# Two-layer conditioned mixer: ternary weights, then NF4 weights with LoRA

A Trainium2 kernel in raw Bass, and a series of changes to it. Each change is traced through the code, then its result is given.

The kernel sends 16 tiles of 128 rows through two layers, 32 steps in all, with semaphores between five hand-written queues. The sync engine loads tiles, mixing tables and weight codes; the tensor engine transposes each tile (`turn_x`), multiplies it by the layer's weights (`main`) and applies the token's mixing table (`mix`). The scalar engine writes rounded high parts and the vector engine mostly the remainders, so that each product is a sum of high and low terms; Pool adds bias and finishes dequantized weights. While layer 0 runs on the ternary `T0`, sixteen pieces of layer 1's NF4 weights (the last finished in step 16) are built through straight lines, maxima, a scale and a LoRA product in `wT`, then split into `Wh` and `Wl`. The buffers `acc`, `z`, `xT`, `wT`, `line`, `ys` and `q_raw` are reused from step to step, and counted waits such as `s_acc`, `s_res` and `s_Wl`, together with each queue's own order, govern that reuse.

## The inputs

The reference program's inputs, by name, type and shape:

~~~text
x: float32 [32, 64, 1024]
itok_B_0_15: int32 [32]
L0_cond_weights: float32 [16, 64, 64]
L0_ffn_w: float32 [1024, 1024]
L0_ffn_b: float32 [1024]
L1_cond_weights: float32 [16, 64, 64]
L1_ffn_q_weight: int32 [1024, 1024]
L1_ffn_q_scale: float32 [16384]
L1_ffn_bias: float32 [1024]
L1_ffn_lora_A: float32 [8, 1024]
L1_ffn_lora_B: float32 [1024, 8]
~~~

## The kernel

This version passes the check below.

~~~python
from contextlib import ExitStack
import numpy as np
import concourse.bass as bass
from concourse import mybir
F32 = mybir.dt.float32
F32R = mybir.dt.float32r
I32 = mybir.dt.int32
I8 = mybir.dt.int8
ALU = mybir.AluOpType
ACT = mybir.ActivationFunctionType
P = 128
BANK = 512
THRESHOLD = 0.05
LORA_SCALING = 32.0 / 8.0
NF4_LEVELS = [-1.0, -0.6961928009986877, -0.5250730514526367, -0.39491748809814453,
              -0.28444138169288635, -0.18477343022823334, -0.09105003625154495, 0.0,
              0.07958029955625534, 0.16093020141124725, 0.24611230194568634, 0.33791524171829224,
              0.44070982933044434, 0.5626170039176941, 0.7229568362236023, 1.0]
NF4_ZERO = 7
def line_through(a, level_a, b, level_b):
    f = np.float32
    want = (f(level_a), f(level_b))
    def near(v):
        up = down = f(v)
        yield up
        for _ in range(200):
            up, down = np.nextafter(up, f(9)), np.nextafter(down, f(-9))
            yield up
            yield down
    for slope in near((float(level_b) - float(level_a)) / (b - a)):
        for offset in near(float(level_a) - a * float(slope)):
            if all(f(q * float(slope) + float(offset)) == w for q, w in zip((a, b), want)):
                return float(slope), float(offset)
    raise ValueError("no such line")
def nf4_lines():
    lv = [np.float32(x) for x in NF4_LEVELS]
    z = NF4_ZERO
    above = [line_through(k, lv[z + k], k + 1, lv[z + k + 1]) for k in (1, 3, 5, 7)]
    below = [line_through(-k, -lv[z - k], -k - 1, -lv[z - k - 1]) for k in (1, 3, 5)]
    below.append((-0.5, 1.0 - 0.5 * z))
    for q in range(16):
        d = q - z
        up = max(0.0, *(np.float32(d * s + o) for s, o in above))
        down = max(0.0, *(np.float32(d * s + o) for s, o in below))
        assert np.float32(up) - np.float32(down) == lv[q]
    return above, below
def build(nc, x, itok, mix0, w0, b0, mix1, q_weight, q_scale, b1, lora_a, lora_b, out):
    B, C, T = x.shape
    NCOND = mix0.shape[0]
    G = q_scale.shape[0] * 64 // T // T * (T // 64)
    R = lora_a.shape[0]
    NT = B * C // P
    KB = T // P
    NH = T // BANK
    HB = KB // NH
    ND = KB * NH
    GH = G // NH
    NL = 4
    NC = NL - 1
    LR = 2
    assert C * 2 == P and NH == 2 and ND == NT and G == 16 and R == 8
    above, below = nf4_lines()
    x_v = x.rearrange("(t s) c f -> t (s c) f", s=2)
    out_v = out.rearrange("(t s) c f -> t (s c) f", s=2)
    w0_v = w0.rearrange("(k p) o -> k p o", p=P)
    q_v = q_weight.rearrange("(o p) (h i) -> o h p i", p=P, h=NH)
    scale_v = q_scale.rearrange("(o p g) -> p o g", p=P, g=G)
    lora_b_v = lora_b.rearrange("(o p) r -> p o r", p=P)
    with ExitStack() as ctx:
        def sb(name, shape, dt):
            return ctx.enter_context(nc.sbuf_tensor(name, shape, dt))
        def ps(name, shape):
            return ctx.enter_context(nc.psum_tensor(name, shape, F32))
        def sem(name):
            return ctx.enter_context(nc.semaphore(name))
        X = sb("X", [P, NT, T], F32)
        xin = sb("xin", [P, 2, T], F32)
        T0 = sb("T0", [P, KB, T], F32R)
        Wh = sb("Wh", [P, KB, T], F32R)
        Wl = sb("Wl", [P, KB, T], F32R)
        hh = sb("hh", [P, 2, KB, P], F32R)
        hl = sb("hl", [P, 2, KB, P], F32R)
        ys = sb("ys", [P, BANK], F32)
        yh = sb("yh", [P, NH, BANK], F32R)
        yl = sb("yl", [P, NH, BANK], F32R)
        col_scale = sb("col_scale", [P, T], F32)
        bias = sb("bias", [P, T], F32)
        mix_raw = sb("mix_raw", [P, P], F32)
        mix_h = sb("mix_h", [P, 2, P], F32R)
        mix_l = sb("mix_l", [P, 2, P], F32R)
        loraA = sb("loraA", [P, T], F32R)
        loraB = sb("loraB", [P, T], F32R)
        scales = sb("scales", [P, KB, G], F32)
        ident = sb("ident", [P, P], F32)
        q_raw = sb("q_raw", [P, BANK], I32)
        q_mid = sb("q_mid", [P, 2, BANK], I8)
        side_p = sb("side_p", [P, 2, BANK], F32)
        side_n = sb("side_n", [P, BANK], F32)
        tok = sb("tok", [1, B], I32)
        def w_raw(k):
            return X[:, NT - KB + k, :]
        ones = X[:, 7, 0:P]
        a_raw = X[:, 6, :]
        b_wide = X[:, 5, :].rearrange("p (o r) -> p o r", o=KB)
        b_raw = X[:, 4, 0:KB * R].rearrange("p (o r) -> p o r", o=KB)
        xT = [ps(f"xT{h}", [P, HB, P]) for h in range(NH)]
        acc = [ps(f"acc{n}", [P, BANK]) for n in range(NH)]
        z = ps("z", [P, BANK])
        wT = ps("wT", [P, HB, P])
        line = [ps(f"line{j}", [P, BANK]) for j in range(LR)]
        wT_flat = wT[:, :, :].rearrange("p b c -> p (b c)")
        xT_flat = xT[1][:, :, :].rearrange("p b c -> p (b c)")
        z_last = [z[:, :], xT[0][:, :, :].rearrange("p b c -> p (b c)"), xT_flat]
        NP = 2
        PART = BANK // NP
        acc_part = [acc[1][:, 0:PART], line[0][:, 0:PART]]
        z_part = [z[:, 0:PART], wT_flat[:, 0:PART]]
        col_sum = [wT_flat, xT_flat]
        s_tok = sem("s_tok")
        s_xin = [sem(f"s_xin{k}") for k in range(2)]
        s_win = [sem(f"s_win{k}") for k in range(KB)]
        s_mixin = sem("s_mixin")
        s_b0 = sem("s_b0")
        s_b1 = sem("s_b1")
        s_scales = sem("s_scales")
        s_ain = sem("s_ain")
        s_bin = sem("s_bin")
        s_qin = sem("s_qin")
        s_out = sem("s_out")
        s_zero = sem("s_zero")
        s_ident = sem("s_ident")
        s_fill = sem("s_fill")
        s_settled = sem("s_settled")
        s_xb = sem("s_xb")
        s_xT = sem("s_xT")
        s_hh = sem("s_hh")
        s_hl = sem("s_hl")
        s_acc = sem("s_acc")
        s_ys = sem("s_ys")
        s_yh = sem("s_yh")
        s_ylt0 = sem("s_ylt0")
        s_yl0 = sem("s_yl0")
        s_yl1 = sem("s_yl1")
        s_mixh = sem("s_mixh")
        s_mixl = sem("s_mixl")
        s_z = sem("s_z")
        s_zs = sem("s_zs")
        s_res = sem("s_res")
        s_neg = sem("s_neg")
        s_T0 = sem("s_T0")
        s_sign = sem("s_sign")
        s_abs = sem("s_abs")
        s_abs2 = sem("s_abs2")
        s_sum = sem("s_sum")
        s_colsum = sem("s_colsum")
        s_colscale = sem("s_colscale")
        s_ah = sem("s_ah")
        s_al = sem("s_al")
        s_b4 = sem("s_b4")
        s_bT = sem("s_bT")
        s_loraB = sem("s_loraB")
        s_qmid = sem("s_qmid")
        s_line = sem("s_line")
        s_max = sem("s_max")
        s_lev = sem("s_lev")
        s_wn = sem("s_wn")
        s_wT = sem("s_wT")
        s_Wh = sem("s_Wh")
        s_Wl = sem("s_Wl")
        LAST = 2 * NT - 1
        abs_order = [k ^ 1 for k in range(KB)]
        def need(eng, s, v):
            if not isinstance(v, int) or v > 0:
                eng.wait_ge(s, v)
        def tile_of(g, layer):
            return X[:, bass.ds(g - layer * NT, 1), :].rearrange("p a f -> p (a f)")
        def half_of(g, layer, n):
            return tile_of(g, layer)[:, n * BANK:(n + 1) * BANK]
        def exists(g):
            return not isinstance(g, int) or 0 <= g <= LAST
        def layer_of(g, layer):
            return g // NT if isinstance(g, int) else layer
        def has_piece(d, layer):
            return 0 <= d < ND if isinstance(d, int) else layer == 0
        def steps(eng, one, loop, start=None, last=None):
            for layer in range(2):
                first = layer * NT
                if start and layer == 0:
                    start()
                else:
                    one(first, 0, layer)
                    one(first + 1, 1, layer)
                with eng.Fori(first // 2 + 1, (first + NT) // 2 - 1) as i:
                    loop["i"] = i
                    for parity in range(2):
                        one(2 * i + parity, parity, layer)
                one(first + NT - 2, 0, layer)
                if last and layer == 1:
                    last()
                else:
                    one(first + NT - 1, 1, layer)
        def half_index(g, off, parity, loop):
            if isinstance(g, int):
                return (g + off) // 2
            return loop["i"] + (parity + off) // 2
        block = ctx.enter_context(nc.Block())
        @block.sync
        def _(sp):
            loop = {}
            def load_x(g, parity, layer):
                need(sp, s_xT, NH * (g - 1))
                need(sp, s_xb, g - 1)
                if layer == 0:
                    src = x_v[bass.ds(g, 1)].rearrange("a p f -> p (a f)")
                else:
                    sp.wait_ge(s_res, NH * (g - NT + 1))
                    src = tile_of(g, layer)
                sp.dma_start(xin[:, parity, :], src).then_inc(s_xin[parity], 16)
            def load_mix(g, layer):
                need(sp, s_mixl, g)
                table = mix1 if layer else mix0
                for s in range(2):
                    c = sp.value_load(tok[0:1, bass.ds(2 * (g - layer * NT) + s, 1)],
                                      min_val=0, max_val=NCOND - 1)
                    sp.dma_start(mix_raw[s * C:(s + 1) * C, s * C:(s + 1) * C],
                                 table[bass.ds(c, 1)].rearrange("a c d -> c (a d)")
                                 ).then_inc(s_mixin, 16)
            def load_q(d, o, parity):
                need(sp, s_qmid, d)
                sp.dma_start(q_raw[:, :], q_v[bass.ds(o, 1), parity].rearrange("a p i -> p (a i)")
                             ).then_inc(s_qin, 16)
            def store(g):
                sp.wait_ge(s_res, NH * (g + 1))
                sp.dma_start(out_v[bass.ds(g - NT, 1)].rearrange("a p f -> p (a f)"),
                             tile_of(g, 1)).then_inc(s_out, 16)
            load_x(0, 0, 0)
            for k in range(KB):
                sp.dma_start(w_raw(k), w0_v[k]).then_inc(s_win[k], 16)
                if k == 1:
                    sp.dma_start(tok[:, :], itok.rearrange("(a b) -> a b", a=1)).then_inc(s_tok, 16)
            load_x(1, 1, 0)
            load_q(0, 0, 0)
            sp.wait_ge(s_tok, 16)
            sp.wait_ge(s_fill, 4)
            load_mix(0, 0)
            for r in range(4):
                sp.dma_start(a_raw[32 * r:32 * r + R, :], lora_a).then_inc(s_ain, 16)
            sp.dma_start(scales[:, :, :], scale_v).then_inc(s_scales, 16)
            def one(g, parity, layer):
                if exists(g + 2):
                    load_x(g + 2, parity, layer_of(g + 2, layer))
                if layer == 0 and isinstance(g, int) and g == NT - 2:
                    sp.wait_ge(s_xb, NT)
                    sp.dma_start(bias[:, :], b1.rearrange("(a f) -> a f", a=1).to_broadcast([P, T])
                                 ).then_inc(s_b1, 16)
                if exists(g + 1):
                    load_mix(g + 1, layer_of(g + 1, layer))
                if layer == 0 and not (isinstance(g, int) and g + 1 >= ND):
                    load_q(g + 1, half_index(g, 1, parity, loop), 1 - parity)
                if layer == 1 and not (isinstance(g, int) and g - 2 < NT):
                    store(g - 2)
            steps(sp, one, loop)
            store(LAST - 1)
            done = 0
            for j, width in enumerate([BANK] + [PART] * NP):
                sp.wait_ge(s_res, NH * LAST + 1 + j)
                sp.dma_start(out_v[NT - 1][:, done:done + width],
                             tile_of(LAST, 1)[:, done:done + width]).then_inc(s_out, 16)
                done += width
            sp.wait_ge(s_out, 16 * (NT + NP))
        @block.gpsimd
        def _(pool):
            loop = {}
            def settle():
                pool.sem_inc(s_settled, 1)
            def add_bias(g, parity, layer):
                pool.wait_ge(s_xin[parity], 16 * ((g // 2 if isinstance(g, int) else loop["gi"])
                                                  + 1))
                if isinstance(g, int) and g == 0:
                    pool.wait_ge(s_b0, 16)
                if isinstance(g, int) and g == NT:
                    pool.wait_ge(s_b1, 16)
                settle()
                pool.tensor_tensor(tile_of(g, layer), xin[:, parity, :], bias[:, :], ALU.add
                                   ).then_inc(s_xb, 1)
            def low_y(g, n):
                pool.wait_ge(s_yh, NH * g + n + 1)
                settle()
                pool.tensor_tensor(yl[:, n, :], ys[:, :], yh[:, n, :].bitcast(F32), ALU.subtract
                                   ).then_inc(s_yl0, 1)
            def weight(d, parity, o):
                lev = side_p[:, parity, :]
                pool.wait_ge(s_max, 2 * NC * (d + 1))
                settle()
                pool.tensor_tensor(lev, lev, side_n[:, :], ALU.subtract).then_inc(s_lev, 1)
                pool.wait_ge(s_lev, d + 1)
                settle()
                sc = scales[:, bass.ds(o, 1), parity * GH:(parity + 1) * GH].rearrange(
                    "p a g -> p (a g)").unsqueeze(2).to_broadcast([P, GH, BANK // GH])
                lev3 = lev.rearrange("p (g i) -> p g i", g=GH)
                pool.tensor_tensor(lev3, lev3, sc, ALU.mult).then_inc(s_wn, 1)
            pool.memset(ident[:, :], 0.0).then_inc(s_zero, 1)
            pool.wait_ge(s_zero, 1)
            pool.affine_select(out=ident[:, :], in_=ident[:, :], compare_op=ALU.not_equal, fill=1.0,
                               base=0, pattern=[[-1, P]], channel_multiplier=1).then_inc(s_ident, 1)
            add_bias(0, 0, 0)
            for j in range(1, KB - 1):
                pool.wait_ge(s_abs, j + 1)
                if j == KB - 2:
                    pool.wait_ge(s_abs2, 1)
                if j == 1:
                    pool.tensor_tensor(col_scale[:, :], w_raw(abs_order[0]), w_raw(abs_order[1]),
                                       ALU.add).then_inc(s_sum, 1)
                else:
                    pool.wait_ge(s_sum, j - 1)
                    pool.tensor_tensor(col_scale[:, :], col_scale[:, :], w_raw(abs_order[j]),
                                       ALU.add).then_inc(s_sum, 1)
            pool.wait_ge(s_scales, 16)
            def one(g, parity, layer):
                if exists(g + 1):
                    loop["gi"] = half_index(g, 1, parity, loop)
                    add_bias(g + 1, 1 - parity, layer_of(g + 1, layer))
                if isinstance(g, int) and g == 0:
                    pool.wait_ge(s_xb, 2)
                    pool.wait_ge(s_ah, 1)
                    pool.tensor_tensor(loraA[64:P, :], a_raw[64:P, :], loraA[64:P, :].bitcast(F32),
                                       ALU.subtract).then_inc(s_al, 1)
                    pool.wait_ge(s_al, 1)
                if layer == 0:
                    if not (isinstance(g, int) and g == 0):
                        low_y(g, 0)
                    weight(g, parity, half_index(g, 0, parity, loop))
                    if not (isinstance(g, int) and g == 0):
                        low_y(g, 1)
            steps(pool, one, loop)
        @block.scalar
        def _(act):
            loop = {}
            def high_x(g, parity):
                for h in range(NH):
                    act.wait_ge(s_xT, NH * g + h + 1)
                    if h == 0:
                        need(act, s_acc, NH * (g - 1))
                    act.activation(hh[:, parity, h * HB:(h + 1) * HB, :], xT[h][:, :, :], ACT.Copy
                                   ).then_inc(s_hh, 1)
            def high_mix(g, parity):
                act.wait_ge(s_mixin, 32 * (g + 1))
                need(act, s_z, NH * (g - 1))
                act.activation(mix_h[:, parity, :], mix_raw[:, :], ACT.Copy).then_inc(s_mixh, 1)
            def high_y(g, n, layer):
                m = NH * g + n
                need(act, s_z, m - 1)
                if layer == 0 and not (isinstance(g, int) and g == 0):
                    act.wait_ge(s_ys, m - NH + 1)
                    src = ys[:, :]
                else:
                    act.wait_ge(s_acc, m + 1)
                    src = acc[n][:, :]
                act.activation(yh[:, n, :], src, ACT.Copy).then_inc(s_yh, 1)
            def lines(d, parity, start, stop):
                if start == 0:
                    act.wait_ge(s_qin, 16 * (d + 1))
                    need(act, s_line, 2 * NL * (d - 1))
                    act.activation(q_mid[:, parity, :], q_raw[:, :], ACT.Copy,
                                   bias=-float(NF4_ZERO)).then_inc(s_qmid, 1)
                    act.wait_ge(s_qmid, d + 1)
                for number in range(start, stop):
                    side, j = divmod(number, NL)
                    slope, offset = (above, below)[side][j]
                    if j == 0 and side == 0:
                        need(act, s_wT, d - 1)
                        dst = side_p[:, parity, :]
                    elif j == 0:
                        need(act, s_lev, d)
                        dst = side_n[:, :]
                    else:
                        c = NC * side + j - 1
                        need(act, s_max, 2 * NC * d + c - LR + 1)
                        if isinstance(d, int) and d == 0:
                            act.wait_ge(s_loraB, NH)
                        dst = line[c % LR][:, :]
                    act.activation(dst, q_mid[:, parity, :], ACT.Copy, scale=slope, bias=offset
                                   ).then_inc(s_line, 1)
            def high_w(d, parity, o):
                act.wait_ge(s_wT, d + 1)
                act.activation(Wh[:, parity * HB:(parity + 1) * HB, bass.ds(o * P, P)], wT[:, :, :],
                               ACT.Copy).then_inc(s_Wh, 1)
            act.dma_start(b_raw, lora_b_v).then_inc(s_bin, 16)
            act.dma_start(bias[:, :], b0.rearrange("(a f) -> a f", a=1).to_broadcast([P, T])
                          ).then_inc(s_b0, 16)
            high_x(0, 0)
            for k in abs_order:
                if k % 2:
                    act.wait_ge(s_win[k], 16)
                    act.activation(T0[:, k, :], w_raw(k), ACT.Sign).then_inc(s_sign, 1)
                    act.wait_ge(s_sign, k // 2 + 1)
                else:
                    act.wait_ge(s_T0, k + 1)
                act.activation(w_raw(k), w_raw(k), ACT.Abs).then_inc(s_abs, 1)
                if k == KB - 1:
                    high_x(1, 1)
            def start():
                for n in range(NH):
                    high_y(0, n, 0)
                high_x(2, 0)
                high_mix(0, 0)
                for h in range(NH):
                    act.wait_ge(s_bT, h + 1)
                    act.activation(loraB[:, h * BANK:(h + 1) * BANK], line[h][:, :], ACT.Copy
                                   ).then_inc(s_loraB, 1)
                lines(0, 0, 0, 3)
                act.wait_ge(s_ain, 64)
                act.activation(loraA[:, :], a_raw, ACT.Copy).then_inc(s_ah, 1)
                lines(0, 0, 3, 6)
                for n in range(NH):
                    act.wait_ge(s_colsum, n + 1)
                    act.activation(col_scale[:, n * BANK:(n + 1) * BANK], col_sum[n], ACT.Copy,
                                   scale=1.0 / T).then_inc(s_colscale, 1)
                lines(0, 0, 6, 8)
                high_mix(1, 1)
                lines(1, 1, 0, 1)
                high_y(1, 0, 0)
                lines(1, 1, 1, 6)
                high_w(0, 0, 0)
                lines(1, 1, 6, 8)
                high_y(1, 1, 0)
            def one(g, parity, layer):
                if exists(g + 1):
                    high_x(g + 1, 1 - parity)
                high_mix(g, parity)
                if layer == 0:
                    lines(g, parity, 0, 4)
                high_y(g, 0, layer)
                if layer == 0:
                    lines(g, parity, 4, 6)
                if has_piece(g - 1, layer):
                    high_w(g - 1, 1 - parity, half_index(g, -1, parity, loop))
                if layer == 0:
                    lines(g, parity, 6, 8)
                high_y(g, 1, layer)
            def last():
                high_mix(LAST, LAST % 2)
                high_y(LAST, 0, 1)
                for q in range(NP):
                    act.wait_ge(s_acc, NH * LAST + 2 + q)
                    act.wait_ge(s_z, NH * LAST)
                    act.activation(yh[:, 1, q * PART:(q + 1) * PART], acc_part[q], ACT.Copy
                                   ).then_inc(s_yh, 1)
            steps(act, one, loop, start, last)
        @block.vector
        def _(dve):
            loop = {}
            def low_mix(g, parity):
                dve.wait_ge(s_mixh, g + 1)
                dve.tensor_tensor(mix_l[:, parity, :], mix_raw[:, :],
                                  mix_h[:, parity, :].bitcast(F32), ALU.subtract
                                  ).then_inc(s_mixl, 1)
            def low_x(g, parity):
                for h in range(NH):
                    dve.wait_ge(s_hh, NH * g + h + 1)
                    blocks = slice(h * HB, (h + 1) * HB)
                    dve.tensor_tensor(hl[:, parity, blocks, :], xT[h][:, :, :],
                                      hh[:, parity, blocks, :].bitcast(F32), ALU.subtract
                                      ).then_inc(s_hl, 1)
            def leave_y(g, n, layer):
                m = NH * g + n
                if isinstance(g, int) and g == 0:
                    dve.wait_ge(s_yh, n + 1)
                    dve.tensor_tensor(yl[:, n, :], acc[n][:, :], yh[:, n, :].bitcast(F32),
                                      ALU.subtract).then_inc(s_ylt0, 1)
                elif layer == 0:
                    dve.wait_ge(s_acc, m + 1)
                    need(dve, s_yl0, m - NH)
                    if isinstance(g, int) and g == 1:
                        dve.wait_ge(s_colscale, n + 1)
                    dve.tensor_tensor(ys[:, :], acc[n][:, :],
                                      col_scale[:, n * BANK:(n + 1) * BANK], ALU.mult
                                      ).then_inc(s_ys, 1)
                else:
                    dve.wait_ge(s_yh, m + 1)
                    dve.tensor_tensor(yl[:, n, :], acc[n][:, :], yh[:, n, :].bitcast(F32),
                                      ALU.subtract).then_inc(s_yl1, 1)
            def result(g, n, layer, bank=z[:, :]):
                dve.wait_ge(s_z, NH * g + n + 1)
                dve.wait_ge(s_xb, g + 1)
                t = half_of(g, layer, n)
                dve.tensor_tensor(t, t, bank, ALU.add).then_inc(s_res, 1)
            def scale_z(n):
                dve.wait_ge(s_z, n + 1)
                dve.wait_ge(s_colscale, n + 1)
                dve.tensor_tensor(z[:, :], z[:, :], col_scale[:, n * BANK:(n + 1) * BANK],
                                  ALU.mult).then_inc(s_zs, 1)
                dve.wait_ge(s_zs, n + 1)
            def maxima(d, parity, start, stop):
                for c in range(start, stop):
                    side, j = divmod(c, NC)
                    dst = side_n[:, :] if side else side_p[:, parity, :]
                    dve.wait_ge(s_line, 2 * NL * d + NL * side + j + 2)
                    if j == 0:
                        ins = dve.scalar_tensor_tensor(dst, dst, 0.0, line[c % LR][:, :],
                                                       ALU.max, ALU.max)
                    else:
                        dve.wait_ge(s_max, 2 * NC * d + c)
                        ins = dve.tensor_tensor(dst, dst, line[c % LR][:, :], ALU.max)
                    ins.then_inc(s_max, 1)
            def low_w(d, parity, o):
                dve.wait_ge(s_Wh, d + 1)
                part = (slice(None), slice(parity * HB, (parity + 1) * HB), bass.ds(o * P, P))
                dve.tensor_tensor(Wl[part], wT[:, :, :], Wh[part].bitcast(F32), ALU.subtract
                                  ).then_inc(s_Wl, 1)
            for where, value in ((X[:, 5, :], 0.0), (mix_raw[:, :], 0.0), (ones, 1.0),
                                 (a_raw, 0.0)):
                dve.memset(where, value).then_inc(s_fill, 1)
            dve.wait_ge(s_bin, 16)
            dve.wait_ge(s_fill, 1)
            dve.tensor_scalar(b_raw, b_raw, LORA_SCALING, None, ALU.mult).then_inc(s_b4, 1)
            dve.wait_ge(s_b4, 1)
            for c in (0, 64):
                dve.tensor_copy(b_wide[:, :, c:c + R].bitcast(F32R), b_raw).then_inc(s_b4, 1)
            dve.wait_ge(s_b4, 3)
            for c in (32, 96):
                dve.tensor_tensor(b_wide[:, :, c:c + R], b_raw, b_wide[:, :, 0:R],
                                  ALU.subtract).then_inc(s_b4, 1)
            for k in range(KB):
                if k % 2:
                    dve.wait_ge(s_abs, k)
                    dve.scalar_tensor_tensor(T0[:, k, :], w_raw(k), THRESHOLD,
                                             T0[:, k, :].bitcast(F32), ALU.is_ge, ALU.mult
                                             ).then_inc(s_T0, 1)
                else:
                    dve.wait_ge(s_win[k], 16)
                    dve.tensor_scalar(T0[:, k, :], w_raw(k), -THRESHOLD, None, ALU.is_le
                                      ).then_inc(s_neg, 1)
                    dve.wait_ge(s_neg, k // 2 + 1)
                    dve.scalar_tensor_tensor(T0[:, k, :], w_raw(k), THRESHOLD,
                                             T0[:, k, :].bitcast(F32), ALU.is_ge, ALU.subtract
                                             ).then_inc(s_T0, 1)
                if k == 0:
                    low_x(0, 0)
            low_x(1, 1)
            def start():
                for n in range(NH):
                    leave_y(0, n, 0)
                dve.wait_ge(s_abs, KB)
                dve.tensor_tensor(w_raw(abs_order[-2]), w_raw(abs_order[-2]),
                                  w_raw(abs_order[-1]), ALU.add).then_inc(s_abs2, 1)
                low_x(2, 0)
                low_mix(0, 0)
                maxima(0, 0, 0, 4)
                leave_y(1, 0, 0)
                maxima(0, 0, 4, 6)
                scale_z(0)
                result(0, 0, 0)
                low_mix(1, 1)
                maxima(1, 1, 0, 4)
                low_w(0, 0, 0)
                maxima(1, 1, 4, 6)
                leave_y(1, 1, 0)
                scale_z(1)
            def one(g, parity, layer):
                if exists(g - 2):
                    result(g - 2, 1, layer_of(g - 2, layer))
                if exists(g + 1):
                    low_x(g + 1, 1 - parity)
                low_mix(g, parity)
                if layer == 0:
                    maxima(g, parity, 0, 1)
                leave_y(g, 0, layer)
                if layer == 0:
                    maxima(g, parity, 1, 2)
                if exists(g - 1):
                    result(g - 1, 0, layer_of(g - 1, layer))
                if layer == 0:
                    maxima(g, parity, 2, 4)
                if has_piece(g - 1, layer):
                    low_w(g - 1, 1 - parity, half_index(g, -1, parity, loop))
                if layer == 0:
                    maxima(g, parity, 4, 6)
                leave_y(g, 1, layer)
            def low_part(q):
                dve.wait_ge(s_yh, NH * LAST + 2 + q)
                cols = slice(q * PART, (q + 1) * PART)
                dve.tensor_tensor(yl[:, 1, cols], acc_part[q], yh[:, 1, cols].bitcast(F32),
                                  ALU.subtract).then_inc(s_yl1, 1)
            def result_part(q):
                dve.wait_ge(s_z, NH * LAST + 2 + q)
                t = half_of(LAST, 1, 1)[:, q * PART:(q + 1) * PART]
                dve.tensor_tensor(t, t, z_part[q], ALU.add).then_inc(s_res, 1)
            def last():
                result(LAST - 2, 1, 1)
                low_mix(LAST, LAST % 2)
                leave_y(LAST, 0, 1)
                result(LAST - 1, 0, 1, z_last[0])
                result(LAST - 1, 1, 1, z_last[1])
                low_part(0)
                result(LAST, 0, 1, z_last[2])
                low_part(1)
                result_part(0)
                result_part(1)
            steps(dve, one, loop, start, last)
        @block.tensor
        def _(pe):
            loop = {}
            def turn_x(g, parity):
                pe.wait_ge(s_xin[parity], 16 * ((g // 2 if isinstance(g, int) else loop["gi"]) + 1))
                need(pe, s_hl, NH * g)
                for k in range(KB):
                    mm = pe.transpose(xT[k // HB][:, k % HB, :], xin[:, parity, k * P:(k + 1) * P],
                                      ident[:, :])
                    if k % HB == HB - 1:
                        mm.then_inc(s_xT, 1)
            def main(g, n, parity, layer, bank=None, cols=None):
                bank = acc[n][:, :] if bank is None else bank
                cols = slice(n * BANK, (n + 1) * BANK) if cols is None else cols
                before = layer_of(g - 1, layer)
                if isinstance(g, int) and g == 1:
                    pe.wait_ge(s_ylt0, n + 1)
                elif before == 0:
                    pe.wait_ge(s_ys, NH * (g - 2) + n + 1)
                else:
                    pe.wait_ge(s_yl1, NH * (g - 1 - NT) + n + 1)
                if n == 0:
                    pe.wait_ge(s_hl, NH * (g + 1))
                if layer == 0:
                    terms = [(hh, T0), (hl, T0)]
                else:
                    terms = [(hh, Wh), (hl, Wh), (hh, Wl)]
                for k in range(KB):
                    if isinstance(g, int) and g == NT and k % HB == 0:
                        pe.wait_ge(s_Wl, ND // NH * (n + 1) - 1 + k // HB)
                    for j, (a, b) in enumerate(terms):
                        mm = pe.matmul(bank, a[:, parity, k, :], b[:, k, cols],
                                       start=(k == 0 and j == 0),
                                       stop=(k == KB - 1 and j == len(terms) - 1))
                mm.then_inc(s_acc, 1)
            def main_first():
                pe.wait_ge(s_hl, NH)
                for k in range(KB):
                    if k == KB - 2:
                        turn_x(1, 1)
                    pe.wait_ge(s_T0, k + 1)
                    for n in range(NH):
                        for a in (hh, hl):
                            mm = pe.matmul(acc[n][:, :], a[:, 0, k, :],
                                           T0[:, k, n * BANK:(n + 1) * BANK],
                                           start=(k == 0 and a is hh),
                                           stop=(k == KB - 1 and a is hl))
                        if k == KB - 1:
                            mm.then_inc(s_acc, 1)
            def mix(g, n, parity, layer, bank=None):
                m = NH * g + n
                if bank is None:
                    need(pe, s_res, m)
                    bank = z[:, :]
                if isinstance(g, int) and g == 0:
                    pe.wait_ge(s_ylt0, n + 1)
                elif layer == 0:
                    pe.wait_ge(s_yl0, m - NH + 1)
                else:
                    pe.wait_ge(s_yl1, m - NH * NT + 1)
                if n == 0:
                    pe.wait_ge(s_mixl, g + 1)
                mix_terms(bank, parity, n, slice(0, BANK))
            def mix_terms(bank, parity, n, cols):
                terms = [(mix_h, yh), (mix_h, yl), (mix_l, yh)]
                for j, (a, b) in enumerate(terms):
                    mm = pe.matmul(bank, a[:, parity, :], b[:, n, cols], start=(j == 0),
                                   stop=(j == len(terms) - 1))
                mm.then_inc(s_z, 1)
            def turn_w(d, parity, o):
                pe.wait_ge(s_wn, d + 1)
                need(pe, s_Wl, d)
                for j in range(HB):
                    k = parity * HB + j
                    pe.matmul(wT[:, j, :], side_p[:, parity, j * P:(j + 1) * P], ident[:, :],
                              is_transpose=True, start=True, stop=False)
                    mm = pe.matmul(wT[:, j, :], loraA[:, k * P:(k + 1) * P],
                                   loraB[:, bass.ds(o * P, P)], start=False, stop=True)
                mm.then_inc(s_wT, 1)
            pe.wait_ge(s_ident, 1)
            turn_x(0, 0)
            pe.wait_ge(s_b4, 5)
            for o in range(KB):
                mm = pe.transpose(line[o // HB][:, o % HB * P:(o % HB + 1) * P], b_wide[:, o, :],
                                  ident[:, :])
                if o % HB == HB - 1:
                    mm.then_inc(s_bT, 1)
            def start():
                main_first()
                turn_x(2, 0)
                main(1, 0, 1, 0)
                pe.wait_ge(s_sum, KB - 2)
                pe.wait_ge(s_fill, 3)
                pe.wait_ge(s_hl, NH * 3)
                for n in range(NH):
                    pe.matmul(col_sum[n], ones, col_scale[:, n * BANK:(n + 1) * BANK],
                              start=True, stop=True).then_inc(s_colsum, 1)
                mix(0, 0, 0, 0)
                main(1, 1, 1, 0)
                mix(0, 1, 0, 0)
                pe.wait_ge(s_colscale, NH)
                pe.wait_ge(s_loraB, NH)
                pe.wait_ge(s_al, 1)
                turn_w(0, 0, 0)
            def one(g, parity, layer):
                if exists(g + 1):
                    loop["gi"] = half_index(g, 1, parity, loop)
                    turn_x(g + 1, 1 - parity)
                main(g, 0, parity, layer)
                if exists(g - 1):
                    mix(g - 1, 0, 1 - parity, layer_of(g - 1, layer))
                if has_piece(g - 1, layer):
                    turn_w(g - 1, 1 - parity, half_index(g, -1, parity, loop))
                main(g, 1, parity, layer)
                if exists(g - 1):
                    mix(g - 1, 1, 1 - parity, layer_of(g - 1, layer))
            def last():
                parity = LAST % 2
                main(LAST, 0, parity, 1)
                mix(LAST - 1, 0, 1 - parity, 1)
                mix(LAST - 1, 1, 1 - parity, 1, z_last[1])
                for q in range(NP):
                    main(LAST, 1, parity, 1, acc_part[q],
                         slice(BANK + q * PART, BANK + (q + 1) * PART))
                    if q == 0:
                        mix(LAST, 0, parity, 1, z_last[2])
                pe.wait_ge(s_res, NH * (LAST - 1) + 1)
                for q in range(NP):
                    pe.wait_ge(s_yl1, NH * (LAST - NT) + 2 + q)
                    mix_terms(z_part[q], parity, 1, slice(q * PART, (q + 1) * PART))
            steps(pe, one, loop, start, last)
def kernel(**inputs):
    import numpy as _np
    import concourse.bacc as _bacc
    from concourse import mybir as _mybir
    from concourse.bass_utils import run_bass_kernel_spmd as _run
    names = ["x", "itok_B_0_15", "L0_cond_weights", "L0_ffn_w", "L0_ffn_b", "L1_cond_weights",
             "L1_ffn_q_weight", "L1_ffn_q_scale", "L1_ffn_bias", "L1_ffn_lora_A", "L1_ffn_lora_B"]
    nc = _bacc.Bacc("TRN2", target_bir_lowering=False, num_devices=1, dynamic_dma_scratch_size=1024)
    arrays, args = {}, []
    for name in names:
        a = _np.ascontiguousarray(inputs[name])
        arrays[f"in_{name}"] = a
        args.append(nc.dram_tensor(f"in_{name}", a.shape, _mybir.dt.from_np(a.dtype),
                                   kind="ExternalInput").ap())
    shape = arrays["in_x"].shape
    args.append(nc.dram_tensor("out_0", shape, _mybir.dt.float32, kind="ExternalOutput").ap())
    build(nc, *args)
    r = _run(nc, [arrays], core_ids=[0])
    return r.results[0]["out_0"]
~~~

## The check

Each version is built for the chip and then run in the instruction-level simulator with its race detector on. The run must end, and the outputs must be finite and agree with the reference within bounds. A version can fail by a data race (a PSUM bank conflict among them), a semaphore race, a deadlock, NaN or inf, wrong values, a read of memory that it has not written, or a refusal by the build. The simulator fills memory that was never written with NaN and refuses most reads of bytes that still belong to an earlier tile.

## Change 1, to the kernel above

~~~diff
--- before.py
+++ after.py
@@ -326,12 +326,12 @@
                     pool.tensor_tensor(loraA[64:P, :], a_raw[64:P, :], loraA[64:P, :].bitcast(F32),
                                        ALU.subtract).then_inc(s_al, 1)
                     pool.wait_ge(s_al, 1)
-                if layer == 0:
-                    if not (isinstance(g, int) and g == 0):
-                        low_y(g, 0)
+                if layer == 0 and not (isinstance(g, int) and g == 0):
+                    low_y(g, 0)
+                if layer == 0:
                     weight(g, parity, half_index(g, 0, parity, loop))
-                    if not (isinstance(g, int) and g == 0):
-                        low_y(g, 1)
+                if layer == 0 and not (isinstance(g, int) and g == 0):
+                    low_y(g, 1)
             steps(pool, one, loop)
         @block.scalar
         def _(act):
@@ -438,6 +438,8 @@
                 if layer == 0:
                     lines(g, parity, 6, 8)
                 high_y(g, 1, layer)
+                if has_piece(g - 1, layer):
+                    high_w(g - 1, 1 - parity, half_index(g, -1, parity, loop))
             def last():
                 high_mix(LAST, LAST % 2)
                 high_y(LAST, 0, 1)
@@ -703,13 +705,15 @@
                 pe.wait_ge(s_al, 1)
                 turn_w(0, 0, 0)
             def one(g, parity, layer):
+                main(g, 0, parity, layer)
                 if exists(g + 1):
                     loop["gi"] = half_index(g, 1, parity, loop)
                     turn_x(g + 1, 1 - parity)
-                main(g, 0, parity, layer)
                 if exists(g - 1):
                     mix(g - 1, 0, 1 - parity, layer_of(g - 1, layer))
-                if has_piece(g - 1, layer):
+                if has_piece(g - 1, layer) and isinstance(g, int) and g == NT:
+                    turn_w(g - 1, 1 - parity, half_index(g, -1, parity, loop))
+                if has_piece(g - 1, layer) and not (isinstance(g, int) and g == NT):
                     turn_w(g - 1, 1 - parity, half_index(g, -1, parity, loop))
                 main(g, 1, parity, layer)
                 if exists(g - 1):
~~~

The change restructures guards in the Pool and tensor `one`, adds a second `high_w` call after `high_y(g, 1, layer)`, and puts `main(g, 0, ...)` ahead of `turn_x(g + 1, ...)`. Two things are to be checked: whether `main(g, 0, ...)` can finish before `turn_x(g + 1, ...)` is issued, and whether every `high_w` access to `wT` and `Wh` is ordered against `turn_w` and `low_w` through `s_Wh` and `s_Wl`.

In layer 0, `main(g, 0, ...)` waits for `s_ys` at 2(g-2)+1, raised by `leave_y(g - 1, 0)`, and for `s_hl` at 2(g+1), raised by `low_x(g)`. `low_x(g)` reads the `xT` banks that `turn_x(g)` filled a step earlier. `turn_x(g + 1)` waits for that same `s_hl` count, so `main(g, 0, ...)` can finish before it is issued.

In `one(2)` the scalar engine now runs `high_w(1)` twice, before `lines(g, parity, 6, 8)` and after `high_y(g, 1, layer)`. `start` left `s_Wh` at 1; the first call makes it 2, which releases `low_w(1)`, and that raises `s_Wl` to 2. `turn_w(2)` in the tensor `one(3)` asks for `s_Wl` at 2 and `s_wn` at 3. The second goes back through `weight(2)` and the maxima to the last line of piece 2, still ahead of the repeated call.

No tensor wait up to there covers the repeat, so `turn_w(2)` writes `wT` while the scalar engine may be reading the same bank and quadrants: a data race. The repeat also lifts `s_Wh` to 3, releasing `low_w(2)` too soon, but that stands behind `result(2, 0)`, hence behind `mix(2, 0)`, directly ahead of this `turn_w(2)`.

Verdict: it fails with a data race.

Result: the version failed with a data race.

~~~text
PsumBankConflict: PSUM bank conflict (core 0): PE WRITE(wT) and the earlier Activation READ(wT) both use PSUM bank 5, partitions 0-31, and nothing orders them: the earlier instruction is Activation instruction #66 and engine PE is only synchronized with Activation instructions through #64. Two engines may not access one 2048-byte PSUM bank within the same 32-partition quadrant at the same time, reads included and whether or not their bytes overlap (here partitions 0-127 on Activation and 0-127 on PE): the bank is one single-ported RAM per partition and the hardware does not arbitrate. On trn2 the NEFF runs to completion and NRT reports TRAINIUM_NC_ERROR_TYPE_PSUM_COLLISION (NRT_EXEC_COMPLETED_WITH_ERR, code 1004), a colliding read can return corrupted data and a colliding Activation or DVE write is mostly dropped; measured for every pairing of a PE write, an Activation read or write and a DVE read or write in one block, clean across quadrants and across banks. Order the two with a semaphore wait, or put them on different banks. (neuron-cc's scheduler fences such pairs, in a pass concourse does not run; Tile serializes the accesses to each PSUM bank.)
[cut]
~~~

## Change 2, to the kernel above

~~~diff
--- before.py
+++ after.py
@@ -58,6 +58,8 @@
     NL = 4
     NC = NL - 1
     LR = 2
+    import os
+    LEAD = int('2')
     assert C * 2 == P and NH == 2 and ND == NT and G == 16 and R == 8
     above, below = nf4_lines()
     x_v = x.rearrange("(t s) c f -> t (s c) f", s=2)
@@ -236,7 +238,9 @@
             load_x(0, 0, 0)
             for k in range(KB):
                 sp.dma_start(w_raw(k), w0_v[k]).then_inc(s_win[k], 16)
-                if k == 1:
+                if k == 3:
+                    sp.dma_start(bias[:, :], b0.rearrange("(a f) -> a f", a=1).to_broadcast([P, T])
+                                 ).then_inc(s_b0, 16)
                     sp.dma_start(tok[:, :], itok.rearrange("(a b) -> a b", a=1)).then_inc(s_tok, 16)
             load_x(1, 1, 0)
             load_q(0, 0, 0)
@@ -249,14 +253,14 @@
             def one(g, parity, layer):
                 if exists(g + 2):
                     load_x(g + 2, parity, layer_of(g + 2, layer))
+                if has_piece(g + 1, layer):
+                    load_q(g + 1, half_index(g, 1, parity, loop), 1 - parity)
                 if layer == 0 and isinstance(g, int) and g == NT - 2:
                     sp.wait_ge(s_xb, NT)
                     sp.dma_start(bias[:, :], b1.rearrange("(a f) -> a f", a=1).to_broadcast([P, T])
                                  ).then_inc(s_b1, 16)
                 if exists(g + 1):
                     load_mix(g + 1, layer_of(g + 1, layer))
-                if layer == 0 and not (isinstance(g, int) and g + 1 >= ND):
-                    load_q(g + 1, half_index(g, 1, parity, loop), 1 - parity)
                 if layer == 1 and not (isinstance(g, int) and g - 2 < NT):
                     store(g - 2)
             steps(sp, one, loop)
@@ -303,11 +307,12 @@
             pool.wait_ge(s_zero, 1)
             pool.affine_select(out=ident[:, :], in_=ident[:, :], compare_op=ALU.not_equal, fill=1.0,
                                base=0, pattern=[[-1, P]], channel_multiplier=1).then_inc(s_ident, 1)
-            add_bias(0, 0, 0)
             for j in range(1, KB - 1):
                 pool.wait_ge(s_abs, j + 1)
                 if j == KB - 2:
                     pool.wait_ge(s_abs2, 1)
+                if j == 3:
+                    add_bias(0, 0, 0)
                 if j == 1:
                     pool.tensor_tensor(col_scale[:, :], w_raw(abs_order[0]), w_raw(abs_order[1]),
                                        ALU.add).then_inc(s_sum, 1)
@@ -386,8 +391,6 @@
                 act.activation(Wh[:, parity * HB:(parity + 1) * HB, bass.ds(o * P, P)], wT[:, :, :],
                                ACT.Copy).then_inc(s_Wh, 1)
             act.dma_start(b_raw, lora_b_v).then_inc(s_bin, 16)
-            act.dma_start(bias[:, :], b0.rearrange("(a f) -> a f", a=1).to_broadcast([P, T])
-                          ).then_inc(s_b0, 16)
             high_x(0, 0)
             for k in abs_order:
                 if k % 2:
@@ -423,13 +426,14 @@
                 lines(1, 1, 1, 6)
                 high_w(0, 0, 0)
                 lines(1, 1, 6, 8)
+                lines(2, 0, 0, LEAD)
                 high_y(1, 1, 0)
             def one(g, parity, layer):
                 if exists(g + 1):
                     high_x(g + 1, 1 - parity)
                 high_mix(g, parity)
                 if layer == 0:
-                    lines(g, parity, 0, 4)
+                    lines(g, parity, LEAD, 4)
                 high_y(g, 0, layer)
                 if layer == 0:
                     lines(g, parity, 4, 6)
@@ -437,6 +441,8 @@
                     high_w(g - 1, 1 - parity, half_index(g, -1, parity, loop))
                 if layer == 0:
                     lines(g, parity, 6, 8)
+                if has_piece(g + 1, layer):
+                    lines(g + 1, 1 - parity, 0, LEAD)
                 high_y(g, 1, layer)
             def last():
                 high_mix(LAST, LAST % 2)
@@ -557,9 +563,8 @@
                 maxima(1, 1, 4, 6)
                 leave_y(1, 1, 0)
                 scale_z(1)
+                result(0, 1, 0)
             def one(g, parity, layer):
-                if exists(g - 2):
-                    result(g - 2, 1, layer_of(g - 2, layer))
                 if exists(g + 1):
                     low_x(g + 1, 1 - parity)
                 low_mix(g, parity)
@@ -577,6 +582,8 @@
                 if layer == 0:
                     maxima(g, parity, 4, 6)
                 leave_y(g, 1, layer)
+                if exists(g - 1):
+                    result(g - 1, 1, layer_of(g - 1, layer))
             def low_part(q):
                 dve.wait_ge(s_yh, NH * LAST + 2 + q)
                 cols = slice(q * PART, (q + 1) * PART)
@@ -587,7 +594,6 @@
                 t = half_of(LAST, 1, 1)[:, q * PART:(q + 1) * PART]
                 dve.tensor_tensor(t, t, z_part[q], ALU.add).then_inc(s_res, 1)
             def last():
-                result(LAST - 2, 1, 1)
                 low_mix(LAST, LAST % 2)
                 leave_y(LAST, 0, 1)
                 result(LAST - 1, 0, 1, z_last[0])
~~~

The change moves the `b0` load to the sync queue, delays `add_bias(0, 0, 0)`, issues the first `LEAD` lines of each piece from 2 on early, and moves `result` for half 1 behind `leave_y(g, 1, layer)`. Two things are to be checked: whether early `lines` find `q_mid`, `side_p` and `line` free without a wait cycle, and whether `s_res` still releases `z` to `mix` in order.

`one(g)` issues lines 2 to 7 of piece g and then lines 0 and 1 of piece g+1, so `s_line` still rises by eight per piece in order. The `q_mid` slot of piece d waits for `s_line` at 8(d-1), every reader of piece d-2. `side_p` waits for `s_wT` at d-1, which `high_w(d - 2)` awaited earlier in the same step. Line 1 waits for `s_max` at 6d-1, from `c` 4 of piece d-1. That maximum needs line 6 of piece d-1, already issued, and the vector engine reaches it without `high_y(d - 1, 1)`. `load_q(d)` needs `s_qmid` at d, raised a step before. No cycle forms.

`start` runs `result(0, 0, 0)` and `result(0, 1, 0)`; `one(g)` runs halves 0 and 1 of g-1. So `s_res` equals 2g+n exactly when `z` is free for `mix(g, n)`. `result(g - 1, 1)` needs `mix(g - 1, 1)`, which needs `result(g - 1, 0)` from earlier in that step. `one(30)` brings `s_res` to 60, which `mix(LAST - 1, 0)` awaits.

The `b0` load is issued ahead of sync's first wait, and `add_bias(0, 0, 0)` awaits its 16.

Verdict: it passes the check.

Result: the version passed the check.

## Change 3, to the kernel above

~~~diff
--- before.py
+++ after.py
@@ -326,12 +326,12 @@
                     pool.tensor_tensor(loraA[64:P, :], a_raw[64:P, :], loraA[64:P, :].bitcast(F32),
                                        ALU.subtract).then_inc(s_al, 1)
                     pool.wait_ge(s_al, 1)
-                if layer == 0:
-                    if not (isinstance(g, int) and g == 0):
-                        low_y(g, 0)
+                if layer == 0 and not (isinstance(g, int) and g == 0):
+                    low_y(g, 0)
+                if layer == 0:
                     weight(g, parity, half_index(g, 0, parity, loop))
-                    if not (isinstance(g, int) and g == 0):
-                        low_y(g, 1)
+                if layer == 0 and not (isinstance(g, int) and g == 0):
+                    low_y(g, 1)
             steps(pool, one, loop)
         @block.scalar
         def _(act):
@@ -577,6 +577,8 @@
                 if layer == 0:
                     maxima(g, parity, 4, 6)
                 leave_y(g, 1, layer)
+                if has_piece(g - 1, layer):
+                    low_w(g - 1, 1 - parity, half_index(g, -1, parity, loop))
             def low_part(q):
                 dve.wait_ge(s_yh, NH * LAST + 2 + q)
                 cols = slice(q * PART, (q + 1) * PART)
@@ -703,13 +705,15 @@
                 pe.wait_ge(s_al, 1)
                 turn_w(0, 0, 0)
             def one(g, parity, layer):
+                main(g, 0, parity, layer)
                 if exists(g + 1):
                     loop["gi"] = half_index(g, 1, parity, loop)
                     turn_x(g + 1, 1 - parity)
-                main(g, 0, parity, layer)
                 if exists(g - 1):
                     mix(g - 1, 0, 1 - parity, layer_of(g - 1, layer))
-                if has_piece(g - 1, layer):
+                if has_piece(g - 1, layer) and isinstance(g, int) and g == NT:
+                    turn_w(g - 1, 1 - parity, half_index(g, -1, parity, loop))
+                if has_piece(g - 1, layer) and not (isinstance(g, int) and g == NT):
                     turn_w(g - 1, 1 - parity, half_index(g, -1, parity, loop))
                 main(g, 1, parity, layer)
                 if exists(g - 1):
~~~

The change restructures guards, adds a second `low_w` call after `leave_y(g, 1, layer)`, and puts `main(g, 0, ...)` ahead of `turn_x(g + 1, ...)` on the tensor engine. Two things are to be checked: whether each `s_Wl` count lets `turn_w` write `wT` only after every `low_w` read of the previous piece, and whether `main(g, 0, ...)` has all its operands without needing `turn_x(g + 1, ...)`.

`start` leaves `s_Wl` at 1, and each step now adds two: the first `low_w(d)` makes it 2d, the second 2d+1. `turn_w(3)` asks for 3, which the second `low_w(1)` already supplies. Another line keeps `wT` safe: `mix(d, 0)`, ahead of `turn_w(d)`, waits for `s_res` at 2d, from `result(d - 1, 1)` at the head of the vector `one(d + 1)`. The vector queue is strict FIFO, and both `low_w(d - 1)` calls stand before it.

`main(g, 0, ...)` needs `leave_y(g - 1, 0)` and `low_x(g)`, the latter fed by `turn_x(g)`. It needs nothing of `turn_x(g + 1)`.

The break is at `main(NT, 1, ...)`, which before `k` 4 waits for `s_Wl` at 16, meant as `low_w(15)`. That count comes with the first `low_w(8)`, and after `one(15)` it is 29. The tensor engine therefore reads `Wh` blocks 4 to 7, columns 512 to 1023, in the call right after `turn_w(15)`. `high_w(15)` writes columns 896 to 1023 of those blocks once `s_wT` is 16, unordered against these matmuls: a data race on `Wh`. The first `low_w(15)`, released by `high_w(15)`, likewise writes `Wl` unordered against the same `main(16, 1, ...)`.

Verdict: it fails with a data race.

Result: the version failed with a data race.

~~~text
RaceCondition: Single-core race (core 0)
WRITE(Wh) without proper synchronization with prior op READ(Wh) which is PE instruction #925, but this WRITE is only synchronized with PE instructions through #911.
Prior Instruction I-2467 :  PE Matmult out=[dt.float32@acc1_set:[[512, 128], [1, 512]]] in=[dt.float32r@Wh_set+4608:[[8192, 128], [1, 512]], dt.float32r@hl_set+512:[[2048, 128], [1, 128]]] start_tensor_calc=False stop_tensor_calc=False tile_size=(128, 128) tile_position=(0, 0) 
Current Instruction I-1214 : ACT Activation wait:S[s_wT]>=16 out=[dt.float32r@Wh_set+4992:[[8192, 128], [1024, 4], [1, 128]]] in=[dt.float32@wT_set:[[512, 128], [1, 512]], 0, 1, 0] func=ActivationFunctionType.Copy  update:S[s_Wh]++1
~~~

## Change 4, on top of change 2

~~~diff
--- before.py
+++ after.py
@@ -238,7 +238,7 @@
             load_x(0, 0, 0)
             for k in range(KB):
                 sp.dma_start(w_raw(k), w0_v[k]).then_inc(s_win[k], 16)
-                if k == 3:
+                if k == 5:
                     sp.dma_start(bias[:, :], b0.rearrange("(a f) -> a f", a=1).to_broadcast([P, T])
                                  ).then_inc(s_b0, 16)
                     sp.dma_start(tok[:, :], itok.rearrange("(a b) -> a b", a=1)).then_inc(s_tok, 16)
@@ -311,7 +311,7 @@
                 pool.wait_ge(s_abs, j + 1)
                 if j == KB - 2:
                     pool.wait_ge(s_abs2, 1)
-                if j == 3:
+                if j == 4:
                     add_bias(0, 0, 0)
                 if j == 1:
                     pool.tensor_tensor(col_scale[:, :], w_raw(abs_order[0]), w_raw(abs_order[1]),
~~~

The change issues the `bias` and `tok` loads after weight block 5 instead of block 3, and runs `add_bias(0, 0, 0)` at `j == 4` instead of `j == 3` in the column-sum loop. Two things are to be checked: whether the `s_abs`, `s_b0` and `s_xb` waits around `add_bias` form no cycle, and whether `tok` is complete before `load_mix` reads it.

At `j == 4` Pool has waited for `s_abs` at 5, and `add_bias(0, 0, 0)` then waits for `s_xin[0]` and `s_b0` at 16. `abs_order` is 1, 0, 3, 2, 5, 4, 7, 6, so the fifth block is 5, which needs only `s_win[5]` from outside the scalar queue. The four before it need weight loads and `s_T0` up to 3. Those `T0` blocks need weight loads, the first `s_abs` and `low_x(0, 0)`, which goes back to `turn_x(0, 0)`, `ident` and the first tile. None of these asks for `s_xb`. The `bias` load stands on the sync queue ahead of that queue's first wait, so `s_b0` arrives unconditionally. `s_xb` at 1 is awaited by the load of tile 2 and by `result(0, 0, 0)`, and the sums at `j` 1 to 3 need neither. The `s_abs2` wait comes at `j` 6, after `add_bias`. No cycle exists.

`tok` has one load, and it alone adds to `s_tok`. `sp.wait_ge(s_tok, 16)` stands after the weight loop and before `load_mix(0, 0)`, on the engine that runs `value_load`. The full 16 means that all its data has landed, so every read of `tok` follows it.

Verdict: it passes the check.

Result: the version passed the check.

## Change 5, on top of change 4

~~~diff
--- before.py
+++ after.py
@@ -311,7 +311,7 @@
                 pool.wait_ge(s_abs, j + 1)
                 if j == KB - 2:
                     pool.wait_ge(s_abs2, 1)
-                if j == 4:
+                if j == 3:
                     add_bias(0, 0, 0)
                 if j == 1:
                     pool.tensor_tensor(col_scale[:, :], w_raw(abs_order[0]), w_raw(abs_order[1]),
@@ -490,7 +490,7 @@
                 dve.wait_ge(s_z, NH * g + n + 1)
                 dve.wait_ge(s_xb, g + 1)
                 t = half_of(g, layer, n)
-                dve.tensor_tensor(t, t, bank, ALU.add).then_inc(s_res, 1)
+                dve.tensor_tensor(t, t, z[:, :], ALU.add).then_inc(s_res, 1)
             def scale_z(n):
                 dve.wait_ge(s_z, n + 1)
                 dve.wait_ge(s_colscale, n + 1)
@@ -554,17 +554,22 @@
                 low_mix(0, 0)
                 maxima(0, 0, 0, 4)
                 leave_y(1, 0, 0)
-                maxima(0, 0, 4, 6)
                 scale_z(0)
+                maxima(0, 0, 4, 5)
                 result(0, 0, 0)
+                maxima(0, 0, 5, 6)
+                dve.wait_ge(s_ah, 1)
+                dve.tensor_tensor(loraA[64:P, :], a_raw[64:P, :], loraA[64:P, :].bitcast(F32),
+                                  ALU.subtract).then_inc(s_al, 1)
                 low_mix(1, 1)
                 maxima(1, 1, 0, 4)
                 low_w(0, 0, 0)
                 maxima(1, 1, 4, 6)
                 leave_y(1, 1, 0)
                 scale_z(1)
-                result(0, 1, 0)
             def one(g, parity, layer):
+                if exists(g - 2):
+                    result(g - 2, 1, layer_of(g - 2, layer))
                 if exists(g + 1):
                     low_x(g + 1, 1 - parity)
                 low_mix(g, parity)
~~~

The change returns `add_bias(0, 0, 0)` to `j == 3`, fixes `result` to `z`, adds a `loraA` subtraction on the vector engine, reorders `start`, and calls `result(g - 2, 1, ...)` at the head of `one`. Two things are to be checked: whether `loraA[64:P, :]` holds the low part exactly when `s_al` says so, and whether `result` adds each half once, from the bank `mix` wrote.

The scalar engine writes all of `loraA` and sets `s_ah` to 1. Pool's `one(0)` waits for that 1, subtracts `loraA[64:P, :]` from `a_raw` in place, and adds 1 to `s_al`. The vector `start` now waits for the same `s_ah` and performs the same in-place subtraction, also adding 1 to `s_al`. Its earlier waits reach Pool through `s_xb` at 1 and the column sums, all ahead of Pool's subtraction; nothing on the vector engine waits for `s_al`.

The vector engine therefore reads and writes `loraA[64:P, :]` unordered with Pool's write, a data race. Done one after the other, the second turns the low part back into the high part, while `turn_w(0, 0, 0)` goes ahead at `s_al` 1.

`result` is wrong too. `one(2)` ends with `result(1, 1)` and `one(3)` begins with it, so the half is added twice and `s_res` gains three per step. `last` passes `z_last[1]`, `xT[0]`, but the body reads `z`. These calls stand in `one` and `last`, behind the whole of `start`, so the `loraA` race is met first.

Verdict: it fails with a data race.

Result: the version failed with a data race.

~~~text
RaceCondition: Single-core race (core 0)
READ(loraA) without proper synchronization with prior op WRITE(loraA) which is Pool instruction #16, but this READ is only synchronized with Pool instructions through #14.
Prior Instruction I-673 :  PL TensorTensor wait:S[s_ah]>=1 out=[dt.float32r@loraA_set+65536:[[1024, 64], [1, 1024]]] in=[dt.float32@X_set+1054720:[[16384, 64], [1, 1024]], dt.float32@loraA_set+65536:[[1024, 64], [1, 1024]]] op=AluOpType.subtract  update:S[s_al]++1
Current Instruction I-1419 : DVE TensorTensor wait:S[s_ah]>=1 out=[dt.float32r@loraA_set+65536:[[1024, 64], [1, 1024]]] in=[dt.float32@X_set+1054720:[[16384, 64], [1, 1024]], dt.float32@loraA_set+65536:[[1024, 64], [1, 1024]]] op=AluOpType.subtract  update:S[s_al]++1
~~~

## Change 6, on top of change 2

~~~diff
--- before.py
+++ after.py
@@ -238,7 +238,7 @@
             load_x(0, 0, 0)
             for k in range(KB):
                 sp.dma_start(w_raw(k), w0_v[k]).then_inc(s_win[k], 16)
-                if k == 3:
+                if k == 5:
                     sp.dma_start(bias[:, :], b0.rearrange("(a f) -> a f", a=1).to_broadcast([P, T])
                                  ).then_inc(s_b0, 16)
                     sp.dma_start(tok[:, :], itok.rearrange("(a b) -> a b", a=1)).then_inc(s_tok, 16)
@@ -261,17 +261,14 @@
                                  ).then_inc(s_b1, 16)
                 if exists(g + 1):
                     load_mix(g + 1, layer_of(g + 1, layer))
+                if layer == 0 and not (isinstance(g, int) and g + 1 >= ND):
+                    load_q(g + 1, half_index(g, 1, parity, loop), 1 - parity)
                 if layer == 1 and not (isinstance(g, int) and g - 2 < NT):
                     store(g - 2)
             steps(sp, one, loop)
             store(LAST - 1)
-            done = 0
-            for j, width in enumerate([BANK] + [PART] * NP):
-                sp.wait_ge(s_res, NH * LAST + 1 + j)
-                sp.dma_start(out_v[NT - 1][:, done:done + width],
-                             tile_of(LAST, 1)[:, done:done + width]).then_inc(s_out, 16)
-                done += width
-            sp.wait_ge(s_out, 16 * (NT + NP))
+            store(LAST)
+            sp.wait_ge(s_out, 16 * NT)
         @block.gpsimd
         def _(pool):
             loop = {}
@@ -307,6 +304,7 @@
             pool.wait_ge(s_zero, 1)
             pool.affine_select(out=ident[:, :], in_=ident[:, :], compare_op=ALU.not_equal, fill=1.0,
                                base=0, pattern=[[-1, P]], channel_multiplier=1).then_inc(s_ident, 1)
+            add_bias(0, 0, 0)
             for j in range(1, KB - 1):
                 pool.wait_ge(s_abs, j + 1)
                 if j == KB - 2:
~~~

The change delays the `bias` and `tok` loads to block 5, adds a `load_q` call after `load_mix` and an `add_bias(0, 0, 0)` before the column sums, and stores the last tile whole. Two things are to be checked: whether every wait on `s_qin`, `s_qmid` and `s_xb` still covers the access it guards, and whether the `s_res` wait in `store(LAST)` covers every column.

Pool calls `add_bias(0, 0, 0)` before the column sums and again at `j == 3`. The first call raises `s_xb` to 1. In sync's `one(0)`, the load of tile 2 waits for `s_xT` at 2 and `s_xb` at 1, then overwrites `xin[:, 0, :]` and takes `s_xin[0]` to 32. The second call waits for `s_abs` at 4 and `s_xin[0]` at 16, the latter long since true, and reads `xin[:, 0, :]` with nothing ordering it against that load: a data race on `xin`.

`load_q` also runs twice per step, so `s_qin` grows by 32. Piece 1 passes its wait at 32 while its second load may still write `q_raw`. That load stands behind `load_mix(1, ...)`, which needs `s_mixl` at 1, and `low_mix(0, 0)` follows a wait for `s_abs` at 8. Pool's read asks `s_abs` for just 4, so `xin` is met first.

`store(LAST)` waits for `s_res` at 64. `result(LAST, 0, 1, z_last[2])` is the 63rd increment, `result_part(0)` the 64th and `result_part(1)` the 65th, so columns 768 to 1023 are not covered. That fault lies in the final step.

Verdict: it fails with a data race.

Result: the version failed with a data race.

~~~text
RaceCondition: Single-core race (core 0)
READ(xin) without proper synchronization with prior op WRITE(xin) that updates s_xin0 to 32, but this READ only waited on s_xin0 >= 16. The prior op is SDMA packets on HWDGE queue of SP (qSPDynamicHW) engines 0,1,2,3,4,5,6,7,8,9,10,11,12,13,14,15 (#20 on engine 0).
Prior Instruction I-102 :  SP DMACopy wait:S[s_xb]>=1 out=[dt.float32@xin_set:[[2048, 128], [1, 1024]]] in=[dt.float32@in_x_set+262144:[[1024, 128], [1, 1024]]] queue=qSPDynamicHW mode=Copy oob_is_err=True cce_op=AluOpType.bypass single_packet=False ant_dge_precooked=True  update:S[s_xin0]+=16
Current Instruction I-664 :  PL TensorTensor out=[dt.float32@X_set:[[16384, 128], [1, 1024]]] in=[dt.float32@xin_set:[[2048, 128], [1, 1024]], dt.float32@bias_set:[[1024, 128], [1, 1024]]] op=AluOpType.add  update:S[s_xb]++1
~~~
